# Windowed cross-attention and a product-key expert feed-forward over sixteen batches

A Trainium2 kernel in raw Bass, and a series of changes to it. Each change is traced through the code, then its result is given.

The kernel handles 16 batches in a software pipeline: in the main loop `batch(i, True, True)` runs the attention of batch i together with the feed-forward of batch i - 1, with a first batch of attention only and a last one of feed-forward only. SP issues every DMA, including the trip of the query and key parts through `q_scratch` and `k_scratch`; PE does the matmuls and most transposes, ACT most copies, `Exp` and `Tanh`, DVE the norms, top-k selection and elementwise work, and Pool two power instructions per batch. Almost every buffer is single, so `x_in`, `ctx_sb`, `y`, `c_ps` and `ffn_ps` are reused in each batch. Semaphores that count upward through all batches order the engines. Inside DVE, `link` adds one to `dve_step` and waits for it, which orders a read behind an earlier write on the same engine.

## The inputs

The reference program's inputs, by name, type and shape:

~~~text
x: float32 [16, 128, 256]
ctx_2048: float32 [16, 128, 256]
g_xattn: float32 [1]
g_ffn: float32 [1]
L0_xattn_Wq: float32 [512, 256]
L0_xattn_Wk: float32 [256, 64]
L0_xattn_Wv: float32 [256, 64]
L0_xattn_Wsk: float32 [256, 64]
L0_xattn_Wsv: float32 [256, 64]
L0_xattn_Wo: float32 [256, 256]
L0_ffn_Wq: float32 [256, 512]
L0_ffn_keys: float32 [4, 128, 2, 64]
L0_ffn_e_down: float32 [2048, 256]
L0_ffn_e_up: float32 [2048, 256]
~~~

## The kernel

This version passes the check below.

~~~python
from contextlib import ExitStack
import numpy as np
import concourse.bass as bass
from concourse import mybir
F32 = mybir.dt.float32
BF16 = mybir.dt.bfloat16
U32 = mybir.dt.uint32
ALU = mybir.AluOpType
ACT = mybir.ActivationFunctionType
AX_X = mybir.AxisListType.X
B, T, HID = 16, 128, 256
KC = HID // 128
NH, NKV, D = 32, 8, 8
NP = NH // 2
W_SSM, W_ATT = 64, 32
QB = 64
K1, K2, K3 = 128, 128, 96
KALL = K1 + K2 + K3
A3_LO = T - K3
Q_PART = [0, 0, 0, 1, 1, 2]
K_PART = [0, 1, 2, 0, 1, 0]
R_QK = len(Q_PART) * D
R_ALIBI, N_ALIBI = R_QK, 3
R_MASK = R_ALIBI + N_ALIBI
R_MAX, N_MAX = R_MASK + QB, 2
ROWS = R_MAX + N_MAX
MASKED = -1e30
FH, FK, DK, NK, E = 4, 8, 64, 128, 2048
NI1 = E // NK
NPICK = FH * FK
NG = T // 4
EPS = 1e-5
STORES = 5 * 16
QK_DMAS = len(Q_PART) * 2 * 16
M_DMAS = N_MAX * 16
NFILL = 12
def program(nc, x, ctx_t, g, wq, wk, wv, wsk, wsv, wo, fwq, keys_t, down_t, up,
            c_ident, c_krows, c_qrows, c_iota2, c_iota1, c_ranks, out):
    st = ExitStack()
    with st:
        def sb(name, shape, dt=F32):
            return st.enter_context(nc.sbuf_tensor(name, shape, dt))
        def ps(name):
            return st.enter_context(nc.psum_tensor(name, [128, 512], F32))
        def sem(name):
            return st.enter_context(nc.semaphore(name))
        wq_sb = sb("wq_sb", [128, 2 * KC, HID])
        wk_sb = sb("wk_sb", [128, 2, KC, NKV * D])
        wv_sb = sb("wv_sb", [128, 2, KC, NKV * D])
        wo_sb = sb("wo_sb", [128, 2, HID])
        fwq_sb = sb("fwq_sb", [128, KC, 2 * FH * DK])
        keys_sb = sb("keys_sb", [128, FH, NK])
        down_sb = sb("down_sb", [128, KC, E])
        up_sb = sb("up_sb", [128, NI1, HID])
        ident = sb("ident", [128, 128])
        iota2 = sb("iota2", [128, NK, NG], BF16)
        iota1 = sb("iota1", [128, 4, NI1, NG], BF16)
        ranks = sb("ranks", [128, FK])
        gates = sb("gates", [128, 2])
        half_neg = sb("half_neg", [128, 1])
        x_in = sb("x_in", [128, HID])
        x_res = sb("x_res", [128, HID])
        ctx_sb = sb("ctx_sb", [128, KC, T])
        stats = sb("stats", [128, 6])
        mv = sb("mv", [128, 2])
        var_eps = sb("var_eps", [128, 1])
        rstd = sb("rstd", [128, 1])
        xn = sb("xn", [128, HID])
        xn_t = sb("xn_t", [128, KC, T])
        qk_parts = sb("qk_parts", [128, 3, 3 * T], BF16)
        qk_rest = sb("qk_rest", [128, 3 * T])
        q_op = sb("q_op", [ROWS, NP, 2, 2 * QB], BF16)
        k_op = sb("k_op", [ROWS, NKV, KALL], BF16)
        v_sb = sb("v_sb", [128, 3, NKV, D + 1])
        m_neg = sb("m_neg", [128, NP, 2])
        mt_parts = sb("mt_parts", [2 * NP, N_MAX, 128], BF16)
        probs = sb("probs", [128, 2, 3, 512])
        rden = sb("rden", [128, 2 * NP])
        o_norm = sb("o_norm", [128, 2 * NP, D])
        o_t = sb("o_t", [128, 2, T])
        x2 = sb("x2", [128, HID])
        stats2 = sb("stats2", [128, 6])
        mv2 = sb("mv2", [128, 2])
        var_eps2 = sb("var_eps2", [128, 1])
        rstd2 = sb("rstd2", [128, 1])
        xn2 = sb("xn2", [128, HID])
        xn2_t = sb("xn2_t", [128, KC, T])
        fq_t = sb("fq_t", [128, FH, T])
        sims = sb("sims", [128, 2, FH, NK])
        top_s = sb("top_s", [128, 2, FH, FK])
        top_i = sb("top_i", [128, 2, FH, FK], U32)
        top_if = sb("top_if", [128, 2 * FH, FK])
        pair_s = sb("pair_s", [128, FH, FK, FK])
        fin_s = sb("fin_s", [128, FH, FK])
        fin_i = sb("fin_i", [128, NPICK], U32)
        rank12 = sb("rank12", [128, 2, NPICK], U32)
        hot_r = sb("hot_r", [128, 2 * NPICK, FK])
        val_r = sb("val_r", [128, 2 * NPICK, FK])
        pick_i = sb("pick_i", [128, 2, NPICK])
        beyond = sb("beyond", [128, NPICK])
        picks = sb("picks", [128, 3, NPICK])
        picks_t = sb("picks_t", [128, 3, NG])
        ib = sb("ib", [128, 2, NG], BF16)
        w_parts = sb("w_parts", [128, 3, NG], BF16)
        w_rest = sb("w_rest", [128, NG])
        hot2 = sb("hot2", [128, NK, NG], BF16)
        hot1 = sb("hot1", [128, 4 * NI1, NG], BF16)
        w_hot1 = sb("w_hot1", [128, 3, 4 * NI1, NG], BF16)
        th = sb("th", [128, 2, 512])
        hs = sb("hs", [128, NI1, T])
        act_t = sb("act_t", [128, NI1, T])
        y = sb("y", [128, HID])
        q_scratch = nc.dram_tensor("q_scratch", (3, D, NP, 2 * T), BF16, kind="Internal").ap()
        k_scratch = nc.dram_tensor("k_scratch", (3, D, NKV, KALL), BF16, kind="Internal").ap()
        score_ps = [ps("score_ps0"), ps("score_ps1")]
        o_ps = ps("o_ps")
        att_ps = ps("att_ps")
        h_ps = [ps("h_ps0"), ps("h_ps1")]
        c_ps = ps("c_ps")
        ffn_ps = ps("ffn_ps")
        coef_ps = [c_ps, h_ps[0], h_ps[1], c_ps]
        att_w_loaded = sem("att_w_loaded")
        ffn_w_loaded = sem("ffn_w_loaded")
        up_loaded = sem("up_loaded")
        x_loaded = sem("x_loaded")
        ctx_loaded = sem("ctx_loaded")
        res_loaded = sem("res_loaded")
        parts_stored = sem("parts_stored")
        operands_loaded = sem("operands_loaded")
        max_loaded = sem("max_loaded")
        out_stored = sem("out_stored")
        setup_done = sem("setup_done")
        wq_scaled = sem("wq_scaled")
        gates_ready = sem("gates_ready")
        var_ready = sem("var_ready")
        rstd_ready = sem("rstd_ready")
        xn_ready = sem("xn_ready")
        xn_transposed = sem("xn_transposed")
        xn_t_ready = sem("xn_t_ready")
        qk_projected = sem("qk_projected")
        v_projected = sem("v_projected")
        v_ready = sem("v_ready")
        first_v_ready = sem("first_v_ready")
        hi_ready = sem("hi_ready")
        rest_ready = sem("rest_ready")
        mid_ready = sem("mid_ready")
        parts_ready = sem("parts_ready")
        max_filled = sem("max_filled")
        max_taken = sem("max_taken")
        max_transposed = sem("max_transposed")
        max_split = sem("max_split")
        scores_filled = sem("scores_filled")
        exp_done = sem("exp_done")
        pv_done = sem("pv_done")
        o_normed = sem("o_normed")
        o_transposed = sem("o_transposed")
        o_t_ready = sem("o_t_ready")
        wo_done = sem("wo_done")
        x2_ready = sem("x2_ready")
        var2_ready = sem("var2_ready")
        rstd2_ready = sem("rstd2_ready")
        xn2_ready = sem("xn2_ready")
        xn2_transposed = sem("xn2_transposed")
        xn2_t_ready = sem("xn2_t_ready")
        fq_projected = sem("fq_projected")
        fq_t_ready = sem("fq_t_ready")
        sims_filled = sem("sims_filled")
        sims_ready = sem("sims_ready")
        hot2_ready = sem("hot2_ready")
        hot1_ready = sem("hot1_ready")
        h_filled = sem("h_filled")
        tanh_done = sem("tanh_done")
        hs_ready = sem("hs_ready")
        coef_filled = sem("coef_filled")
        act_ready = sem("act_ready")
        up_done = sem("up_done")
        y_ready = sem("y_ready")
        dve_step = sem("dve_step")
        block = st.enter_context(nc.Block())
        @block.sync
        def _(sp):
            def load(dst, src, s):
                sp.dma_start(dst, src).then_inc(s, 16)
            load(x_in[:, :], x[0, :, :], x_loaded)
            load(ctx_sb[:, :, :], ctx_t[0, :, :, :], ctx_loaded)
            load(ident[:, :], c_ident[:, :], att_w_loaded)
            load(wq_sb[:, :, :], wq.rearrange("(k p) n -> p k n", p=128), att_w_loaded)
            for a, (kk, vv) in enumerate(((wsk, wsv), (wk, wv))):
                load(wk_sb[:, a], kk.rearrange("(k p) n -> p k n", p=128), att_w_loaded)
                load(wv_sb[:, a], vv.rearrange("(k p) n -> p k n", p=128), att_w_loaded)
            load(k_op[R_ALIBI:ROWS, :, :], c_krows[:, :, :], att_w_loaded)
            load(q_op[R_ALIBI:R_MAX, :, :, :], c_qrows[:, :, :, :], att_w_loaded)
            load(wo_sb[:, :, :], wo[:, :, :], att_w_loaded)
            load(gates[:, :], g[:, :], att_w_loaded)
            def operands(i):
                sp.wait_ge(parts_ready, i + 1)
                load(q_scratch.rearrange("a d n t -> (d n) a t"), qk_parts[:, :, 0:2 * T], parts_stored)
                for a, lo, n, at in ((0, 0, QB, 0), (1, 0, QB, QB), (0, 0, T, K1), (1, A3_LO, K3, K1 + K2)):
                    load(k_scratch[:, :, :, at:at + n].rearrange("a d n t -> (d n) a t"),
                         qk_parts[64 * a:64 * a + 64, :, 2 * T + lo:2 * T + lo + n], parts_stored)
                sp.wait_ge(parts_stored, STORES * (i + 1))
                for r, (pq, pk) in enumerate(zip(Q_PART, K_PART)):
                    rows = slice(D * r, D * r + D)
                    load(q_op[rows, :, :, :].rearrange("r p b t -> r (p b t)"), q_scratch[pq].rearrange("d n t -> d (n t)"), operands_loaded)
                    load(k_op[rows, :, :].rearrange("r n t -> r (n t)"), k_scratch[pk].rearrange("d n t -> d (n t)"), operands_loaded)
            def prefetch(i):
                sp.wait_ge(xn_ready, i)
                load(x_in[:, :], x[i, :, :], x_loaded)
                sp.wait_ge(v_projected, i)
                load(ctx_sb[:, :, :], ctx_t[i, :, :, :], ctx_loaded)
            def residual(i):
                sp.wait_ge(x2_ready, i)
                load(x_res[:, :], x[i, :, :], res_loaded)
            def maxima(i):
                sp.wait_ge(max_split, i + 1)
                for part in range(N_MAX):
                    row = R_MAX + part
                    load(q_op[row:row + 1, :, :, :].rearrange("r p b t -> r (p b) t"), mt_parts[:, part, :], max_loaded)
            def store(j):
                sp.wait_ge(y_ready, j + 1)
                sp.dma_start(out[j, :, :], y[:, :]).then_inc(out_stored, 16)
            operands(0)
            load(fwq_sb[:, :, :], fwq.rearrange("(k p) n -> p k n", p=128), ffn_w_loaded)
            load(keys_sb[:, :, :], keys_t[:, :, :], ffn_w_loaded)
            load(ranks[:, :], c_ranks[:, :], ffn_w_loaded)
            prefetch(1)
            load(x_res[:, :], x[0, :, :], res_loaded)
            load(down_sb[:, :, :], down_t.rearrange("(k p) n -> p k n", p=128), ffn_w_loaded)
            load(iota2[:, :, :], c_iota2[:, :, :], ffn_w_loaded)
            load(iota1[:, :, :, :], c_iota1[:, :, :, :], ffn_w_loaded)
            maxima(0)
            load(up_sb[:, :, :], up.rearrange("(a p) n -> p a n", p=128), up_loaded)
            with sp.Fori(1, B - 1) as i:
                operands(i)
                prefetch(i + 1)
                residual(i)
                maxima(i)
                store(i - 1)
            operands(B - 1)
            residual(B - 1)
            maxima(B - 1)
            store(B - 2)
            store(B - 1)
            sp.wait_ge(out_stored, 16 * B)
        @block.gpsimd
        def _(pool):
            pool.memset(half_neg[:, :], -0.5).then_inc(setup_done, 1)
            pool.memset(v_sb[:, :, :, D:D + 1], 1.0).then_inc(setup_done, 1)
            pool.wait_ge(setup_done, 1)
            def norm1(i):
                pool.wait_ge(var_ready, i + 1)
                pool.tensor_tensor(rstd[:, :], var_eps[:, :], half_neg[:, :], ALU.pow).then_inc(rstd_ready, 1)
            def norm2(i):
                pool.wait_ge(var2_ready, i + 1)
                pool.tensor_tensor(rstd2[:, :], var_eps2[:, :], half_neg[:, :], ALU.pow).then_inc(rstd2_ready, 1)
            norm1(0)
            norm2(0)
            with pool.Fori(1, B) as i:
                norm1(i)
                norm2(i)
        @block.scalar
        def _(act):
            act.wait_ge(att_w_loaded, 10 * 16)
            nc.scalar.mul(wq_sb[:, :, :], wq_sb[:, :, :], float(D) ** -0.5).then_inc(wq_scaled, 1)
            nc.scalar.activation(gates[:, :], gates[:, :], ACT.Tanh).then_inc(gates_ready, 1)
            act.wait_ge(setup_done, 2)
            def att_head(i):
                act.wait_ge(xn_transposed, i + 1)
                nc.scalar.copy(xn_t[:, :, :], att_ps[:, 0:KC * T].rearrange("p (k t) -> p k t", t=T)).then_inc(xn_t_ready, 1)
            def att_parts(i):
                act.wait_ge(qk_projected, i + 1)
                act.wait_ge(parts_stored, STORES * i)
                blocks = "p (h b q) -> p b h q"
                nc.scalar.copy(qk_parts[:, 0, 0:2 * T].rearrange("p (b h q) -> p b h q", b=2, h=2),
                               score_ps[0][:, 0:2 * T].rearrange(blocks, h=2, b=2))
                nc.scalar.copy(qk_parts[:, 0, 2 * T:3 * T], score_ps[0][:, 2 * T:3 * T]).then_inc(hi_ready, 1)
                act.wait_ge(v_projected, i + 1)
                v = score_ps[1][:, 0:3 * NKV * D].rearrange("p (n h d) -> p n h d", n=3, d=D)
                nc.scalar.copy(v_sb[:, 1, :, 0:D], v[:, 1])
                nc.scalar.copy(v_sb[0:K3, 2, :, 0:D], v[0:K3, 2]).then_inc(v_ready, 1)
                act.wait_ge(rest_ready, i + 1)
                nc.scalar.copy(qk_parts[:, 1, :], qk_rest[:, :]).then_inc(mid_ready, 1)
            def ffn_head(j):
                act.wait_ge(xn2_transposed, j + 1)
                nc.scalar.copy(xn2_t[:, :, :], ffn_ps[:, 0:KC * T].rearrange("p (k t) -> p k t", t=T)).then_inc(xn2_t_ready, 1)
            def ffn_sims(j):
                act.wait_ge(fq_projected, j + 1)
                nc.scalar.copy(fq_t[:, :, :], c_ps[:, :].rearrange("p (h t) -> p h t", t=T)).then_inc(fq_t_ready, 1)
                act.wait_ge(sims_filled, j + 1)
                for half in range(2):
                    nc.scalar.copy(sims[:, half], h_ps[half][:, :].rearrange("p (h n) -> p h n", n=NK)).then_inc(sims_ready, 1)
            def tanhs(j):
                for c in range(4):
                    act.wait_ge(h_filled, 4 * j + c + 1)
                    nc.scalar.activation(th[:, c % 2, :], h_ps[c % 2][:, :], ACT.Tanh, scale=0.5).then_inc(tanh_done, 1)
            def exps(i):
                for c in range(4):
                    act.wait_ge(pv_done, 4 * i + c - 1 if c else 4 * i)
                    for s in range(3):
                        n = 3 * c + s
                        keys = K3 if s == 2 else 128
                        act.wait_ge(scores_filled, NFILL * i + n + 1)
                        nc.scalar.activation(probs[0:keys, c % 2, s, :], score_ps[n % 2][0:keys, :], ACT.Exp).then_inc(exp_done, 1)
            def att_tail(i):
                act.wait_ge(o_transposed, i + 1)
                src = att_ps[:, 0:2 * 128].rearrange("p (b h q) -> p h b q", b=2, h=2)
                nc.scalar.copy(o_t[:, :, :].rearrange("p h (b q) -> p h b q", b=2), src).then_inc(o_t_ready, 1)
            att_head(0)
            att_parts(0)
            exps(0)
            att_tail(0)
            with act.Fori(1, B) as i:
                att_head(i)
                ffn_head(i - 1)
                att_parts(i)
                ffn_sims(i - 1)
                tanhs(i - 1)
                exps(i)
                att_tail(i)
            ffn_head(B - 1)
            ffn_sims(B - 1)
            tanhs(B - 1)
        @block.vector
        def _(dve):
            v = nc.vector
            steps = {"n": 0}
            def link(ins):
                steps["n"] += 1
                ins.then_inc(dve_step, 1)
                dve.wait_ge(dve_step, steps["n"])
            def restart():
                dve.sem_clear(dve_step)
                steps["n"] = 0
            def norm(src, stats, mv, var_eps, rstd, xn, var_sem, rstd_sem, i):
                link(v.bn_stats(stats[:, :], src))
                link(v.bn_aggr(mv[:, :], stats[:, :]))
                v.tensor_scalar_add(var_eps[:, :], mv[:, 1:2], EPS).then_inc(var_sem, 1)
                dve.wait_ge(rstd_sem, i + 1)
                return v.tensor_scalar(xn[:, :], src, mv[:, 0:1], rstd[:, 0:1], ALU.subtract, ALU.mult)
            def att_head(i):
                dve.wait_ge(x_loaded, 16 * i + 16)
                dve.wait_ge(xn_transposed, i)
                norm(x_in[:, :], stats, mv, var_eps, rstd, xn, var_ready, rstd_ready, i).then_inc(xn_ready, 1)
            def att_parts(i):
                dve.wait_ge(hi_ready, i + 1)
                blocks, put = "p (h b q) -> p b h q", "p (b h q) -> p b h q"
                v.tensor_tensor(qk_rest[:, 0:2 * T].rearrange(put, b=2, h=2), score_ps[0][:, 0:2 * T].rearrange(blocks, h=2, b=2),
                                qk_parts[:, 0, 0:2 * T].rearrange(put, b=2, h=2), ALU.subtract)
                v.tensor_tensor(qk_rest[:, 2 * T:3 * T], score_ps[0][:, 2 * T:3 * T], qk_parts[:, 0, 2 * T:3 * T],
                                ALU.subtract).then_inc(rest_ready, 1)
                dve.wait_ge(mid_ready, i + 1)
                v.tensor_tensor(qk_parts[:, 2, :], qk_rest[:, :], qk_parts[:, 1, :], ALU.subtract).then_inc(parts_ready, 1)
            def first_v(upper):
                r = slice(64 * upper, 64 * upper + 64)
                src = score_ps[1][r, (1 - upper) * NKV * D:(2 - upper) * NKV * D]
                v.tensor_copy(v_sb[r, 0, :, 0:D], src.rearrange("p (h d) -> p h d", d=D)).then_inc(first_v_ready, 1)
            def top(j, att):
                for half in range(2):
                    dve.wait_ge(sims_ready, 2 * j + half + 1)
                    if att:
                        first_v(half)
                    for h in range(FH):
                        last = v.max(top_s[:, half, h], sims[:, half, h])
                link(last)
                for half in range(2):
                    for h in range(FH):
                        last = v.max_index(top_i[:, half, h], top_s[:, half, h], sims[:, half, h])
                link(v.tensor_tensor(pair_s[:, :, :, :], top_s[:, 0].unsqueeze(3).broadcast_to([128, FH, FK, FK]),
                                     top_s[:, 1].unsqueeze(2).broadcast_to([128, FH, FK, FK]), ALU.add))
                v.tensor_copy(top_if[:, :, :], top_i[:, :, :, :].rearrange("p a h k -> p (a h) k"))
                for h in range(FH):
                    last = v.max(fin_s[:, h], pair_s[:, h].rearrange("p a b -> p (a b)"))
                link(last)
                for h in range(FH):
                    last = v.max_index(fin_i[:, h * FK:(h + 1) * FK], fin_s[:, h], pair_s[:, h].rearrange("p a b -> p (a b)"))
                link(last)
                v.tensor_scalar(rank12[:, 0, :], fin_i[:, :], 3, None, ALU.logical_shift_right)
                link(v.tensor_scalar(rank12[:, 1, :], fin_i[:, :], FK - 1, None, ALU.bitwise_and))
                link(v.tensor_tensor(hot_r[:, :, :],
                                     rank12[:, :, :].rearrange("p a n -> p (a n)").unsqueeze(2).broadcast_to([128, 2 * NPICK, FK]),
                                     ranks[:, :].unsqueeze(1).broadcast_to([128, 2 * NPICK, FK]), ALU.is_equal))
                link(v.tensor_tensor(val_r[:, :, :].rearrange("p (a k) r -> p a k r", k=FK),
                                     hot_r[:, :, :].rearrange("p (a k) r -> p a k r", k=FK),
                                     top_if[:, :, :].unsqueeze(2).broadcast_to([128, 2 * FH, FK, FK]), ALU.mult))
                link(v.tensor_reduce(pick_i[:, :, :].rearrange("p a n -> p (a n)"), val_r[:, :, :], AX_X, ALU.add))
                v.tensor_scalar(beyond[:, :], pick_i[:, 0, :], float(NI1), float(NK - 1), ALU.is_ge, ALU.mult)
                v.tensor_scalar(picks[:, 0, :], pick_i[:, 0, :], float(NI1 - 1), None, ALU.min)
                link(v.tensor_scalar(picks[:, 2, :], fin_s[:, :, :].rearrange("p h k -> p (h k)"), 0.0, 0.5, ALU.max, ALU.mult))
                link(v.tensor_tensor(picks[:, 1, :], pick_i[:, 1, :], beyond[:, :], ALU.max))
                link(v.transpose(picks_t[:, :, :].rearrange("p a g -> p (a g)"), picks[:, :, :].rearrange("p a n -> p (a n)")))
                v.tensor_copy(ib[:, :, :], picks_t[:, 0:2, :])
                link(v.tensor_copy(w_parts[:, 0, :], picks_t[:, 2, :]))
                link(v.tensor_tensor(w_rest[:, :], picks_t[:, 2, :], w_parts[:, 0, :], ALU.subtract))
                v.tensor_tensor(hot2[:, :, :], iota2[:, :, :], ib[:, 1, :].unsqueeze(1).broadcast_to([128, NK, NG]),
                                ALU.is_equal).then_inc(hot2_ready, 1)
                link(v.tensor_copy(w_parts[:, 1, :], w_rest[:, :]))
                v.tensor_tensor(hot1[:, :, :], iota1[:, :, :, :].rearrange("p j a g -> p (j a) g"),
                                ib[:, 0, :].unsqueeze(1).broadcast_to([128, 4 * NI1, NG]), ALU.is_equal)
                link(v.tensor_tensor(w_parts[:, 2, :], w_rest[:, :], w_parts[:, 1, :], ALU.subtract))
                for part in range(3):
                    v.tensor_tensor(w_hot1[:, part], hot1[:, :, :],
                                    w_parts[:, part, :].unsqueeze(1).broadcast_to([128, 4 * NI1, NG]), ALU.mult).then_inc(hot1_ready, 1)
            def hidden(j, c):
                dve.wait_ge(tanh_done, 4 * j + c + 1)
                v.scalar_tensor_tensor(out=hs[:, 4 * c:4 * c + 4, :].rearrange("p a t -> p (a t)"), in0=th[:, c % 2, :],
                                       scalar=1.0, in1=h_ps[c % 2][:, :], op0=ALU.add, op1=ALU.mult).then_inc(hs_ready, 1)
            def maxima(i, n):
                dve.wait_ge(max_filled, NFILL * i + n + 1)
                bank = score_ps[n % 2]
                if n < 4:
                    dst, src = m_neg[:, 4 * n:4 * n + 4, 0], bank[:, :].rearrange("p (a k) -> p a k", k=K1)
                else:
                    m = n - 4
                    dst = m_neg[:, 2 * m:2 * m + 2, 1]
                    src = bank[:, 0:2 * (K2 + K3)].rearrange("p (a k) -> p a k", k=K2 + K3)
                v.tensor_reduce(dst, src, AX_X, ALU.max, negate=True).then_inc(max_taken, 1)
            def max_parts(i):
                dve.wait_ge(max_transposed, i + 1)
                dve.wait_ge(max_loaded, M_DMAS * i)
                mt = att_ps[0:2 * NP, 2 * T:3 * T]
                link(v.tensor_copy(mt_parts[:, 0, :], mt))
                v.tensor_tensor(mt_parts[:, 1, :], mt, mt_parts[:, 0, :], ALU.subtract).then_inc(max_split, 1)
            def activations(j):
                for c in range(4):
                    dve.wait_ge(coef_filled, 4 * j + c + 1)
                    if c == 0:
                        dve.wait_ge(hs_ready, 4 * j + 4)
                    gs = slice(c * 8, c * 8 + 8)
                    view = "p a (j g) -> p g j a"
                    v.tensor_tensor(act_t[:, :, :].rearrange(view, j=4)[:, gs],
                                    coef_ps[c][:, :].rearrange("p (g j a) -> p g j a", j=4, a=NI1),
                                    hs[:, :, :].rearrange(view, j=4)[:, gs], ALU.mult).then_inc(act_ready, 1)
            def ffn_tail(j):
                dve.wait_ge(up_done, j + 1)
                dve.wait_ge(out_stored, 16 * j)
                v.scalar_tensor_tensor(out=y[:, :], in0=ffn_ps[:, HID:2 * HID], scalar=gates[:, 1:2], in1=x2[:, :],
                                       op0=ALU.mult, op1=ALU.add).then_inc(y_ready, 1)
            def att_tail(i):
                dve.wait_ge(pv_done, 4 * i + 4)
                o = o_ps[:, 0:2 * NP * (D + 1)].rearrange("p (n d) -> p n d", d=D + 1)
                link(v.reciprocal(rden[:, :], o[:, :, D]))
                v.tensor_tensor(o_norm[:, :, :], o[:, :, 0:D], rden[:, :].unsqueeze(2).broadcast_to([128, 2 * NP, D]),
                                ALU.mult).then_inc(o_normed, 1)
                dve.wait_ge(wo_done, i + 1)
                dve.wait_ge(res_loaded, 16 * i + 16)
                v.scalar_tensor_tensor(out=x2[:, :], in0=att_ps[:, HID:2 * HID], scalar=gates[:, 0:1], in1=x_res[:, :],
                                       op0=ALU.mult, op1=ALU.add).then_inc(x2_ready, 1)
                dve.wait_ge(x2_ready, i + 1)
                dve.wait_ge(xn2_transposed, i)
                norm(x2[:, :], stats2, mv2, var_eps2, rstd2, xn2, var2_ready, rstd2_ready, i).then_inc(xn2_ready, 1)
            def batch(i, att, ffn):
                j = i - 1
                if att:
                    att_head(i)
                    att_parts(i)
                    dve.wait_ge(v_projected, i + 1)
                    if not ffn:
                        first_v(0)
                        first_v(1)
                if ffn:
                    top(j, att)
                for c in range(4):
                    if ffn:
                        hidden(j, c)
                    if att:
                        for n in range(3 * c, 3 * c + 3):
                            maxima(i, n)
                if att:
                    max_parts(i)
                if ffn:
                    activations(j)
                    ffn_tail(j)
                if att:
                    att_tail(i)
            dve.wait_ge(gates_ready, 1)
            batch(0, True, False)
            with dve.Fori(1, B) as i:
                restart()
                dve.wait_ge(ffn_w_loaded, 6 * 16)
                batch(i, True, True)
            restart()
            batch(B, False, True)
        @block.tensor
        def _(pe):
            mm = nc.tensor.matmul
            def att_head(i):
                pe.wait_ge(xn_ready, i + 1)
                pe.wait_ge(o_t_ready, i)
                for k in range(KC):
                    last = nc.tensor.transpose(att_ps[:, k * T:(k + 1) * T], xn[:, k * 128:(k + 1) * 128], ident[:, :])
                last.then_inc(xn_transposed, 1)
            def ffn_head(j):
                pe.wait_ge(xn2_ready, j + 1)
                for k in range(KC):
                    last = nc.tensor.transpose(ffn_ps[:, k * T:(k + 1) * T], xn2[:, k * 128:(k + 1) * 128], ident[:, :])
                last.then_inc(xn2_transposed, 1)
            def project(i):
                pe.wait_ge(ctx_loaded, 16 * i + 16)
                pe.wait_ge(xn_t_ready, i + 1)
                pe.wait_ge(exp_done, NFILL * i)
                src = [ctx_sb, xn_t]
                for c in range(2):
                    for k in range(2 * KC):
                        mm(score_ps[0][:, c * T:(c + 1) * T], wq_sb[:, k, c * 128:(c + 1) * 128],
                           src[k // KC][:, k % KC, :], start=(k == 0), stop=(k == 2 * KC - 1))
                for a in range(2):
                    for k in range(KC):
                        last = mm(score_ps[0][64 * a:64 * a + 64, 2 * T:3 * T], wk_sb[:, a, k, :], src[a][:, k, :],
                                  start=(k == 0), stop=(k == KC - 1))
                last.then_inc(qk_projected, 1)
                n = NKV * D
                for slot, a, rows, lo, m in ((0, 1, 64, 0, 64), (1, 0, 0, 0, T), (2, 1, 0, A3_LO, K3)):
                    for k in range(KC):
                        last = mm(score_ps[1][rows:rows + m, slot * n:(slot + 1) * n], src[a][:, k, lo:lo + m],
                                  wv_sb[:, a, k, :], start=(k == 0), stop=(k == KC - 1))
                last.then_inc(v_projected, 1)
            def sub_keys(j):
                pe.wait_ge(xn2_t_ready, j + 1)
                pe.wait_ge(act_ready, 4 * j)
                for h in range(FH):
                    for k in range(KC):
                        last = mm(c_ps[:, h * T:(h + 1) * T], fwq_sb[:, k, h * 128:(h + 1) * 128], xn2_t[:, k, :],
                                  start=(k == 0), stop=(k == KC - 1))
                last.then_inc(fq_projected, 1)
                pe.wait_ge(fq_t_ready, j + 1)
                for h in range(FH):
                    for half in range(2):
                        r = slice(64 * half, 64 * half + 64)
                        last = mm(h_ps[half][:, h * NK:(h + 1) * NK], fq_t[r, h, :], keys_sb[r, h, :], start=True, stop=True)
                last.then_inc(sims_filled, 1)
            def hidden(j, c):
                if c < 2:
                    pe.wait_ge(sims_ready, 2 * j + c + 1)
                else:
                    pe.wait_ge(hs_ready, 4 * j + c - 1)
                for a in range(4):
                    for k in range(KC):
                        at = (4 * c + a) * NK
                        last = mm(h_ps[c % 2][:, a * T:(a + 1) * T], down_sb[:, k, at:at + NK], xn2_t[:, k, :],
                                  start=(k == 0), stop=(k == KC - 1))
                last.then_inc(h_filled, 1)
            def max_scores(i, n):
                if n == 0:
                    pe.wait_ge(operands_loaded, QK_DMAS * (i + 1))
                    pe.wait_ge(rest_ready, i + 1)
                elif n == 1:
                    pe.wait_ge(v_ready, i + 1)
                    pe.wait_ge(first_v_ready, 2 * i + 2)
                else:
                    pe.wait_ge(max_taken, NFILL * i + n - 1)
                qb = 0 if n < 4 else 1
                pairs = range(4 * n, 4 * n + 4) if n < 4 else range(2 * (n - 4), 2 * (n - 4) + 2)
                lo, width = (0, K1) if qb == 0 else (K1, K2 + K3)
                for at, p in enumerate(pairs):
                    last = mm(score_ps[n % 2][:, at * width:(at + 1) * width],
                              q_op[0:R_MAX, p, qb, :],
                              k_op[0:R_MAX, p // 2, lo:lo + width], start=True, stop=True)
                last.then_inc(max_filled, 1)
            def transpose_max(i):
                pe.wait_ge(max_taken, NFILL * i + NFILL)
                pe.wait_ge(x2_ready, i)
                nc.tensor.transpose(att_ps[0:2 * NP, 2 * T:3 * T], m_neg[:, :, :].rearrange("p n b -> p (n b)"),
                                    ident[:, :]).then_inc(max_transposed, 1)
            def coefficients(j, c):
                if c == 0:
                    pe.wait_ge(hot2_ready, j + 1)
                    pe.wait_ge(hot1_ready, 3 * j + 3)
                elif c < 3:
                    pe.wait_ge(hs_ready, 4 * j + 2 + c)
                else:
                    pe.wait_ge(act_ready, 4 * j + 1)
                for gi in range(8):
                    gg = 8 * c + gi
                    for part in range(3):
                        last = mm(coef_ps[c][:, gi * 64:(gi + 1) * 64], hot2[:, :, gg], w_hot1[:, part, :, gg],
                                  start=(part == 0), stop=(part == 2))
                last.then_inc(coef_filled, 1)
            def scores(i, c, s):
                n = 3 * c + s
                if n == 0:
                    pe.wait_ge(max_loaded, M_DMAS * (i + 1))
                if n >= 2:
                    pe.wait_ge(exp_done, NFILL * i + n - 1)
                bank = score_ps[n % 2]
                for at in range(2):
                    kv = 2 * c + (at if s == 2 else s)
                    tile = 2 if s == 2 else at
                    qb = 0 if tile == 0 else 1
                    lo, keys = ((0, K1), (K1, K2), (K1 + K2, K3))[tile]
                    last = mm(bank[0:keys, at * 256:(at + 1) * 256], k_op[:, kv, lo:lo + keys],
                              q_op[:, 2 * kv:2 * kv + 2, qb, :], start=True, stop=True)
                last.then_inc(scores_filled, 1)
            def times_v(i, c):
                pe.wait_ge(exp_done, NFILL * i + 3 * c + 3)
                if c == 0:
                    pe.wait_ge(o_normed, i)
                for h in range(2):
                    kv = 2 * c + h
                    for pair in range(2):
                        p = 2 * kv + pair
                        cols = slice(pair * 128, pair * 128 + 128)
                        cols2 = slice(256 + pair * 128, 256 + pair * 128 + 128)
                        cols3 = slice(h * 256 + pair * 128, h * 256 + pair * 128 + 128)
                        w = D + 1
                        o0, o1 = o_ps[:, p * w:(p + 1) * w], o_ps[:, (NP + p) * w:(NP + p + 1) * w]
                        mm(o0, probs[:, c % 2, h, cols], v_sb[:, 0, kv, :], start=True, stop=True)
                        mm(o1, probs[:, c % 2, h, cols2], v_sb[:, 1, kv, :], start=True, stop=False)
                        last = mm(o1, probs[0:K3, c % 2, 2, cols3], v_sb[0:K3, 2, kv, :], start=False, stop=True)
                last.then_inc(pv_done, 1)
            def up_project(j, a):
                if a == 0:
                    pe.wait_ge(act_ready, 4 * j + 4)
                    pe.wait_ge(y_ready, j)
                last = mm(ffn_ps[:, HID:2 * HID], act_t[:, a, :], up_sb[:, a, :], start=(a == 0), stop=(a == NI1 - 1))
                if a == NI1 - 1:
                    last.then_inc(up_done, 1)
            def att_tail(i):
                pe.wait_ge(o_normed, i + 1)
                for qb in range(2):
                    last = nc.tensor.transpose(att_ps[:, qb * 128:(qb + 1) * 128],
                                               o_norm[:, qb * NP:(qb + 1) * NP, :].rearrange("p n d -> p (n d)"), ident[:, :])
                last.then_inc(o_transposed, 1)
                pe.wait_ge(o_t_ready, i + 1)
                for h in range(2):
                    last = mm(att_ps[:, HID:2 * HID], o_t[:, h, :], wo_sb[:, h, :], start=(h == 0), stop=(h == 1))
                last.then_inc(wo_done, 1)
            def batch(i, att, ffn):
                j = i - 1
                if att:
                    att_head(i)
                if ffn:
                    ffn_head(j)
                if att:
                    project(i)
                if ffn:
                    sub_keys(j)
                for c in range(4):
                    if ffn:
                        hidden(j, c)
                    if att:
                        for n in range(3 * c, 3 * c + 3):
                            max_scores(i, n)
                if att:
                    transpose_max(i)
                if ffn:
                    for c in range(4):
                        coefficients(j, c)
                for c in range(4):
                    if att:
                        for s in range(3):
                            scores(i, c, s)
                    if ffn:
                        for a in range(4 * c, 4 * c + 4):
                            up_project(j, a)
                    if att and c:
                        times_v(i, c - 1)
                if att:
                    times_v(i, 3)
                    att_tail(i)
            pe.wait_ge(att_w_loaded, 10 * 16)
            pe.wait_ge(wq_scaled, 1)
            pe.wait_ge(setup_done, 2)
            batch(0, True, False)
            pe.wait_ge(ffn_w_loaded, 6 * 16)
            pe.wait_ge(up_loaded, 16)
            with pe.Fori(1, B) as i:
                batch(i, True, True)
            batch(B, False, True)
def constants():
    import ml_dtypes
    bf = ml_dtypes.bfloat16
    keys = np.concatenate([np.arange(QB), np.arange(QB), np.arange(T), np.arange(A3_LO, T)])
    window = np.concatenate([np.full(QB, W_SSM), np.full(QB, W_ATT), np.full(K2, W_SSM), np.full(K3, W_ATT)])
    first = np.concatenate([np.zeros(K1), np.full(K2 + K3, QB)])
    delta = first[None, :] + np.arange(QB)[:, None] - keys[None, :]
    krows = np.concatenate([
        np.broadcast_to(keys, (N_ALIBI, KALL)),
        np.where((delta >= 0) & (delta < window[None, :]), 0.0, MASKED),
        np.ones((N_MAX, KALL)),
    ])
    krows = np.broadcast_to(krows[:, None, :], (ROWS - R_ALIBI, NKV, KALL)).astype(bf)
    slope = np.power(np.float32(2.0), (-8.0 * np.arange(NH, dtype=np.float32) / NH).astype(np.float32)).astype(np.float32)
    rest, parts = slope, []
    for _ in range(N_ALIBI):
        parts.append(rest.astype(bf))
        rest = rest - parts[-1].astype(np.float32)
    qrows = np.zeros((R_MAX - R_ALIBI, NP, 2, 2, QB), bf)
    qrows[:N_ALIBI] = np.stack(parts).reshape(N_ALIBI, NP, 1, 2, 1)
    qrows[N_ALIBI:] = np.eye(QB)[:, None, None, None, :]
    qrows = qrows.reshape(R_MAX - R_ALIBI, NP, 2, 2 * QB)
    iota2 = np.broadcast_to(np.arange(NK)[None, :, None], (128, NK, NG)).astype(bf)
    own = np.arange(128)[:, None] // 32 == np.arange(4)[None, :]
    iota1 = np.where(own[:, :, None], np.arange(NI1)[None, None, :], -1)
    iota1 = np.broadcast_to(iota1[..., None], (128, 4, NI1, NG)).astype(bf)
    return {
        "c_ident": np.eye(128, dtype=np.float32), "c_krows": krows, "c_qrows": qrows,
        "c_iota2": iota2, "c_iota1": iota1,
        "c_ranks": np.broadcast_to(np.arange(FK, dtype=np.float32), (128, FK)),
    }
def kernel(x, ctx_2048, g_xattn, g_ffn, L0_xattn_Wq, L0_xattn_Wk, L0_xattn_Wv, L0_xattn_Wsk, L0_xattn_Wsv,
           L0_xattn_Wo, L0_ffn_Wq, L0_ffn_keys, L0_ffn_e_down, L0_ffn_e_up):
    import concourse.bacc as bacc
    from concourse.bass_utils import run_bass_kernel_spmd
    a = np.asarray
    arrays = {
        "x": a(x),
        "ctx_t": a(ctx_2048).transpose(0, 2, 1).reshape(B, KC, 128, T).transpose(0, 2, 1, 3),
        "g": np.broadcast_to(np.concatenate([a(g_xattn), a(g_ffn)]), (128, 2)),
        "wq": a(L0_xattn_Wq).reshape(2 * HID, NP, 2, D).transpose(0, 2, 3, 1).reshape(2 * HID, HID),
        "wk": a(L0_xattn_Wk).reshape(HID, NKV, D).transpose(0, 2, 1).reshape(HID, NKV * D),
        "wv": a(L0_xattn_Wv),
        "wsk": a(L0_xattn_Wsk).reshape(HID, NKV, D).transpose(0, 2, 1).reshape(HID, NKV * D),
        "wsv": a(L0_xattn_Wsv),
        "wo": a(L0_xattn_Wo).reshape(NP, 2, D, HID).transpose(0, 2, 1, 3).reshape(128, 2, HID),
        "fwq": a(L0_ffn_Wq),
        "keys_t": a(L0_ffn_keys).transpose(2, 3, 0, 1).reshape(2 * DK, FH, NK),
        "down_t": a(L0_ffn_e_down).T, "up": a(L0_ffn_e_up),
        **constants(),
    }
    nc = bacc.Bacc("TRN2", target_bir_lowering=False, num_devices=1)
    aps = []
    for name, v in arrays.items():
        arrays[name] = v = np.ascontiguousarray(v)
        aps.append(nc.dram_tensor(name, v.shape, mybir.dt.from_np(v.dtype), kind="ExternalInput").ap())
    aps.append(nc.dram_tensor("out", (B, T, HID), F32, kind="ExternalOutput").ap())
    program(nc, *aps)
    r = run_bass_kernel_spmd(nc, [arrays], core_ids=[0])
    return r.results[0]["out"]
~~~

## The check

Each version is built for the chip and then run in the instruction-level simulator with its race detector on. The run must end, and the outputs must be finite and agree with the reference within bounds. A version can fail by a data race (a PSUM bank conflict among them), a semaphore race, a deadlock, NaN or inf, wrong values, a read of memory that it has not written, or a refusal by the build. The simulator fills memory that was never written with NaN and refuses most reads of bytes that still belong to an earlier tile.

## Change 1, to the kernel above

~~~diff
--- before.py
+++ after.py
@@ -365,9 +365,9 @@
                 for half in range(2):
                     for h in range(FH):
                         last = v.max_index(top_i[:, half, h], top_s[:, half, h], sims[:, half, h])
-                link(v.tensor_tensor(pair_s[:, :, :, :], top_s[:, 0].unsqueeze(3).broadcast_to([128, FH, FK, FK]),
-                                     top_s[:, 1].unsqueeze(2).broadcast_to([128, FH, FK, FK]), ALU.add))
-                v.tensor_copy(top_if[:, :, :], top_i[:, :, :, :].rearrange("p a h k -> p (a h) k"))
+                v.tensor_tensor(pair_s[:, :, :, :], top_s[:, 0].unsqueeze(3).broadcast_to([128, FH, FK, FK]),
+                                top_s[:, 1].unsqueeze(2).broadcast_to([128, FH, FK, FK]), ALU.add)
+                link(v.tensor_copy(top_if[:, :, :], top_i[:, :, :, :].rearrange("p a h k -> p (a h) k")))
                 for h in range(FH):
                     last = v.max(fin_s[:, h], pair_s[:, h].rearrange("p a b -> p (a b)"))
                 link(last)
@@ -390,12 +390,12 @@
                 link(v.transpose(picks_t[:, :, :].rearrange("p a g -> p (a g)"), picks[:, :, :].rearrange("p a n -> p (a n)")))
                 v.tensor_copy(ib[:, :, :], picks_t[:, 0:2, :])
                 link(v.tensor_copy(w_parts[:, 0, :], picks_t[:, 2, :]))
-                link(v.tensor_tensor(w_rest[:, :], picks_t[:, 2, :], w_parts[:, 0, :], ALU.subtract))
+                v.tensor_tensor(w_rest[:, :], picks_t[:, 2, :], w_parts[:, 0, :], ALU.subtract)
                 v.tensor_tensor(hot2[:, :, :], iota2[:, :, :], ib[:, 1, :].unsqueeze(1).broadcast_to([128, NK, NG]),
                                 ALU.is_equal).then_inc(hot2_ready, 1)
+                link(v.tensor_tensor(hot1[:, :, :], iota1[:, :, :, :].rearrange("p j a g -> p (j a) g"),
+                                     ib[:, 0, :].unsqueeze(1).broadcast_to([128, 4 * NI1, NG]), ALU.is_equal))
                 link(v.tensor_copy(w_parts[:, 1, :], w_rest[:, :]))
-                v.tensor_tensor(hot1[:, :, :], iota1[:, :, :, :].rearrange("p j a g -> p (j a) g"),
-                                ib[:, 0, :].unsqueeze(1).broadcast_to([128, 4 * NI1, NG]), ALU.is_equal)
                 link(v.tensor_tensor(w_parts[:, 2, :], w_rest[:, :], w_parts[:, 1, :], ALU.subtract))
                 for part in range(3):
                     v.tensor_tensor(w_hot1[:, part], hot1[:, :, :],
~~~

In `top`, the step waits after the `pair_s` add and after the `w_rest` subtract are dropped, and waits are placed after the `top_if` copy and after `hot1`, which moves ahead of the second `w_parts` copy. Two things are to be checked: whether `pair_s` is fully written before `v.max` reads it, and whether `w_rest` is fully written before the copy into `w_parts[:, 1, :]` reads it.

The `pair_s` add stands directly before the `top_if` copy on DVE's strict FIFO queue. `link` makes DVE wait for the copy's increment of `dve_step`, which comes behind the add, so `v.max` reads a finished `pair_s`. The `w_rest` subtract is followed by `hot2` and `hot1`, and the link on `hot1` covers it before the copy into `w_parts[:, 1, :]`. Both places hold.

The input of the `top_if` copy remains. In batch 1 `restart()` zeroes the count, `norm` links twice, and the last `v.max` into `top_s` links a third time. Then come 2 × 4 unlinked `v.max_index` writes of `top_i`, the unlinked add, and the copy, which reads all of `top_i`. DVE's newest wait is for step 3, ahead of all eight writes.

The Trainium skill, "VectorE: DVE Perf Modes", says the drain does not make a same-engine read-after-write safe. It also reports that one intervening op, here the add, removes the stale read, so a chip may escape harm; by the check's rule the read of `top_i` is a data race.

Verdict: it fails with a data race.

Result: the version failed with a data race.

~~~text
RaceCondition: Single-core race (core 0)
READ(top_i) without proper synchronization with prior op WRITE(top_i) which is DVE instruction #48, but this READ is only synchronized with DVE instructions through #47.
Prior Instruction I-491 : DVE MaxIndex wait:S[dve_step]>=3 out=[dt.uint32@top_i_set:[[64, 128], [1, 8]]] in=[dt.float32@top_s_set:[[64, 128], [1, 8]], dt.float32@sims_set:[[1024, 128], [1, 128]]] 
Current Instruction I-500 : DVE TensorCopy out=[dt.float32@top_if_set:[[64, 128], [1, 64]]] in=[dt.uint32@top_i_set:[[64, 128], [1, 64]]]  update:S[dve_step]++1
~~~

## Change 2, to the kernel above

~~~diff
--- before.py
+++ after.py
@@ -193,7 +193,12 @@
             load(wo_sb[:, :, :], wo[:, :, :], att_w_loaded)
             load(gates[:, :], g[:, :], att_w_loaded)
             def operands(i):
+                scores_before, loads_before = NFILL * i, QK_DMAS * i
+                if not isinstance(i, int):
+                    scores_before, loads_before = sp.snap(scores_before), sp.snap(loads_before)
                 sp.wait_ge(parts_ready, i + 1)
+                sp.wait_ge(scores_filled, scores_before)
+                sp.wait_ge(operands_loaded, loads_before)
                 load(q_scratch.rearrange("a d n t -> (d n) a t"), qk_parts[:, :, 0:2 * T], parts_stored)
                 for a, lo, n, at in ((0, 0, QB, 0), (1, 0, QB, QB), (0, 0, T, K1), (1, A3_LO, K3, K1 + K2)):
                     load(k_scratch[:, :, :, at:at + n].rearrange("a d n t -> (d n) a t"),
@@ -365,9 +370,9 @@
                 for half in range(2):
                     for h in range(FH):
                         last = v.max_index(top_i[:, half, h], top_s[:, half, h], sims[:, half, h])
-                link(v.tensor_tensor(pair_s[:, :, :, :], top_s[:, 0].unsqueeze(3).broadcast_to([128, FH, FK, FK]),
-                                     top_s[:, 1].unsqueeze(2).broadcast_to([128, FH, FK, FK]), ALU.add))
-                v.tensor_copy(top_if[:, :, :], top_i[:, :, :, :].rearrange("p a h k -> p (a h) k"))
+                v.tensor_tensor(pair_s[:, :, :, :], top_s[:, 0].unsqueeze(3).broadcast_to([128, FH, FK, FK]),
+                                top_s[:, 1].unsqueeze(2).broadcast_to([128, FH, FK, FK]), ALU.add)
+                link(v.tensor_copy(top_if[:, :, :], top_i[:, :, :, :].rearrange("p a h k -> p (a h) k")))
                 for h in range(FH):
                     last = v.max(fin_s[:, h], pair_s[:, h].rearrange("p a b -> p (a b)"))
                 link(last)
@@ -390,12 +395,12 @@
                 link(v.transpose(picks_t[:, :, :].rearrange("p a g -> p (a g)"), picks[:, :, :].rearrange("p a n -> p (a n)")))
                 v.tensor_copy(ib[:, :, :], picks_t[:, 0:2, :])
                 link(v.tensor_copy(w_parts[:, 0, :], picks_t[:, 2, :]))
-                link(v.tensor_tensor(w_rest[:, :], picks_t[:, 2, :], w_parts[:, 0, :], ALU.subtract))
+                v.tensor_tensor(w_rest[:, :], picks_t[:, 2, :], w_parts[:, 0, :], ALU.subtract)
                 v.tensor_tensor(hot2[:, :, :], iota2[:, :, :], ib[:, 1, :].unsqueeze(1).broadcast_to([128, NK, NG]),
                                 ALU.is_equal).then_inc(hot2_ready, 1)
+                link(v.tensor_tensor(hot1[:, :, :], iota1[:, :, :, :].rearrange("p j a g -> p (j a) g"),
+                                     ib[:, 0, :].unsqueeze(1).broadcast_to([128, 4 * NI1, NG]), ALU.is_equal))
                 link(v.tensor_copy(w_parts[:, 1, :], w_rest[:, :]))
-                v.tensor_tensor(hot1[:, :, :], iota1[:, :, :, :].rearrange("p j a g -> p (j a) g"),
-                                ib[:, 0, :].unsqueeze(1).broadcast_to([128, 4 * NI1, NG]), ALU.is_equal)
                 link(v.tensor_tensor(w_parts[:, 2, :], w_rest[:, :], w_parts[:, 1, :], ALU.subtract))
                 for part in range(3):
                     v.tensor_tensor(w_hot1[:, part], hot1[:, :, :],
~~~

`operands` gains waits on `scores_filled` and `operands_loaded`, with counts snapped inside the loop, and two step waits in `top` move to later instructions. Two things are to be checked: whether the two snapped counts can be built and are always reached before `operands` must proceed, and whether the moved waits still cover `pair_s` and `w_rest` before `v.max` and the `w_parts[:, 1, :]` copy read them.

`operands(0)` and `operands(B - 1)` pass Python ints; inside `sp.Fori(1, B - 1)` the two products go through `sp.snap`, which makes values of them on the engine that waits. `scores` adds 12 to `scores_filled` per batch, so `NFILL * i` is complete after batch i - 1, which needs `maxima(i - 1)`, already issued by SP. `operands(i - 1)` issued 12 loads of 16, which is 192, or `QK_DMAS`. Both waits pass.

On DVE's FIFO queue the `pair_s` add precedes the linked `top_if` copy, and the `w_rest` subtract precedes the linked `hot1`. Each moved wait covers its buffer before `v.max` and the `w_parts[:, 1, :]` copy.

The `top_if` copy itself reads `top_i`. In batch 1 the last wait before it is the third `link`, on the final `v.max` into `top_s`. The eight `v.max_index` writes of `top_i` follow that wait, and the add after them has no link. On a chip one intervening op is measured to remove such a stale read; the check requires a semaphore, so this read is a data race.

Verdict: it fails with a data race.

Result: the version failed with a data race.

~~~text
RaceCondition: Single-core race (core 0)
READ(top_i) without proper synchronization with prior op WRITE(top_i) which is DVE instruction #48, but this READ is only synchronized with DVE instructions through #47.
Prior Instruction I-501 : DVE MaxIndex wait:S[dve_step]>=3 out=[dt.uint32@top_i_set:[[64, 128], [1, 8]]] in=[dt.float32@top_s_set:[[64, 128], [1, 8]], dt.float32@sims_set:[[1024, 128], [1, 128]]] 
Current Instruction I-510 : DVE TensorCopy out=[dt.float32@top_if_set:[[64, 128], [1, 64]]] in=[dt.uint32@top_i_set:[[64, 128], [1, 64]]]  update:S[dve_step]++1
~~~

## Change 3, to the kernel above

~~~diff
--- before.py
+++ after.py
@@ -194,6 +194,8 @@
             load(gates[:, :], g[:, :], att_w_loaded)
             def operands(i):
                 sp.wait_ge(parts_ready, i + 1)
+                sp.wait_ge(scores_filled, NFILL * i)
+                sp.wait_ge(operands_loaded, QK_DMAS * i)
                 load(q_scratch.rearrange("a d n t -> (d n) a t"), qk_parts[:, :, 0:2 * T], parts_stored)
                 for a, lo, n, at in ((0, 0, QB, 0), (1, 0, QB, QB), (0, 0, T, K1), (1, A3_LO, K3, K1 + K2)):
                     load(k_scratch[:, :, :, at:at + n].rearrange("a d n t -> (d n) a t"),
@@ -276,6 +278,8 @@
                 nc.scalar.copy(qk_parts[:, 0, 2 * T:3 * T], score_ps[0][:, 2 * T:3 * T]).then_inc(hi_ready, 1)
                 act.wait_ge(v_projected, i + 1)
                 v = score_ps[1][:, 0:3 * NKV * D].rearrange("p (n h d) -> p n h d", n=3, d=D)
+                nc.scalar.copy(v_sb[0:64, 0, :, 0:D], v[0:64, 1])
+                nc.scalar.copy(v_sb[64:128, 0, :, 0:D], v[64:128, 0])
                 nc.scalar.copy(v_sb[:, 1, :, 0:D], v[:, 1])
                 nc.scalar.copy(v_sb[0:K3, 2, :, 0:D], v[0:K3, 2]).then_inc(v_ready, 1)
                 act.wait_ge(rest_ready, i + 1)
@@ -350,24 +354,19 @@
                                 ALU.subtract).then_inc(rest_ready, 1)
                 dve.wait_ge(mid_ready, i + 1)
                 v.tensor_tensor(qk_parts[:, 2, :], qk_rest[:, :], qk_parts[:, 1, :], ALU.subtract).then_inc(parts_ready, 1)
-            def first_v(upper):
-                r = slice(64 * upper, 64 * upper + 64)
-                src = score_ps[1][r, (1 - upper) * NKV * D:(2 - upper) * NKV * D]
-                v.tensor_copy(v_sb[r, 0, :, 0:D], src.rearrange("p (h d) -> p h d", d=D)).then_inc(first_v_ready, 1)
-            def top(j, att):
+            def top(j):
                 for half in range(2):
                     dve.wait_ge(sims_ready, 2 * j + half + 1)
-                    if att:
-                        first_v(half)
+                    dve.wait_ge(gates_ready, 1)
                     for h in range(FH):
                         last = v.max(top_s[:, half, h], sims[:, half, h])
                 link(last)
                 for half in range(2):
                     for h in range(FH):
                         last = v.max_index(top_i[:, half, h], top_s[:, half, h], sims[:, half, h])
-                link(v.tensor_tensor(pair_s[:, :, :, :], top_s[:, 0].unsqueeze(3).broadcast_to([128, FH, FK, FK]),
-                                     top_s[:, 1].unsqueeze(2).broadcast_to([128, FH, FK, FK]), ALU.add))
-                v.tensor_copy(top_if[:, :, :], top_i[:, :, :, :].rearrange("p a h k -> p (a h) k"))
+                v.tensor_tensor(pair_s[:, :, :, :], top_s[:, 0].unsqueeze(3).broadcast_to([128, FH, FK, FK]),
+                                top_s[:, 1].unsqueeze(2).broadcast_to([128, FH, FK, FK]), ALU.add)
+                link(v.tensor_copy(top_if[:, :, :], top_i[:, :, :, :].rearrange("p a h k -> p (a h) k")))
                 for h in range(FH):
                     last = v.max(fin_s[:, h], pair_s[:, h].rearrange("p a b -> p (a b)"))
                 link(last)
@@ -390,12 +389,12 @@
                 link(v.transpose(picks_t[:, :, :].rearrange("p a g -> p (a g)"), picks[:, :, :].rearrange("p a n -> p (a n)")))
                 v.tensor_copy(ib[:, :, :], picks_t[:, 0:2, :])
                 link(v.tensor_copy(w_parts[:, 0, :], picks_t[:, 2, :]))
-                link(v.tensor_tensor(w_rest[:, :], picks_t[:, 2, :], w_parts[:, 0, :], ALU.subtract))
+                v.tensor_tensor(w_rest[:, :], picks_t[:, 2, :], w_parts[:, 0, :], ALU.subtract)
                 v.tensor_tensor(hot2[:, :, :], iota2[:, :, :], ib[:, 1, :].unsqueeze(1).broadcast_to([128, NK, NG]),
                                 ALU.is_equal).then_inc(hot2_ready, 1)
+                link(v.tensor_tensor(hot1[:, :, :], iota1[:, :, :, :].rearrange("p j a g -> p (j a) g"),
+                                     ib[:, 0, :].unsqueeze(1).broadcast_to([128, 4 * NI1, NG]), ALU.is_equal))
                 link(v.tensor_copy(w_parts[:, 1, :], w_rest[:, :]))
-                v.tensor_tensor(hot1[:, :, :], iota1[:, :, :, :].rearrange("p j a g -> p (j a) g"),
-                                ib[:, 0, :].unsqueeze(1).broadcast_to([128, 4 * NI1, NG]), ALU.is_equal)
                 link(v.tensor_tensor(w_parts[:, 2, :], w_rest[:, :], w_parts[:, 1, :], ALU.subtract))
                 for part in range(3):
                     v.tensor_tensor(w_hot1[:, part], hot1[:, :, :],
@@ -453,12 +452,8 @@
                 if att:
                     att_head(i)
                     att_parts(i)
-                    dve.wait_ge(v_projected, i + 1)
-                    if not ffn:
-                        first_v(0)
-                        first_v(1)
                 if ffn:
-                    top(j, att)
+                    top(j)
                 for c in range(4):
                     if ffn:
                         hidden(j, c)
@@ -545,7 +540,6 @@
                     pe.wait_ge(rest_ready, i + 1)
                 elif n == 1:
                     pe.wait_ge(v_ready, i + 1)
-                    pe.wait_ge(first_v_ready, 2 * i + 2)
                 else:
                     pe.wait_ge(max_taken, NFILL * i + n - 1)
                 qb = 0 if n < 4 else 1
~~~

The `first_v` copies move from DVE to ACT's `att_parts`, `operands` gains two waits, and step waits in `top` move. Two things are to be checked: whether the waits on `NFILL * i` and `QK_DMAS * i` in `operands` can be built on the loop index and are reached, and whether ACT's `v_sb` slot 0 copies are ordered against `times_v` and the next write of `score_ps[1]`.

`NFILL * i` and `QK_DMAS * i` are loop expressions of the same form as `STORES * (i + 1)`, already waited for in `operands`. PE adds 12 to `scores_filled` per batch, and batch i - 1's scores precede `project(i)`, which `parts_ready` depends on. `operands(i - 1)` issued 12 × 16 = 192 counts. Both are reached.

ACT's slot 0 copies precede the copy that raises `v_ready`, on a FIFO queue. `max_scores(i, 1)`, the next writer of `score_ps[1]`, waits for `v_ready` at i + 1, and `times_v(i, c)` stands behind it on PE. `times_v(i - 1, c)` finished reading `v_sb` before `v_projected` rose, since matmuls complete in program order (the Trainium skill, "TensorE: Matmul & The Clock Gate").

In `top`, the third `link` of batch 1 follows the last `v.max` into `top_s`. Eight `v.max_index` writes of `top_i` come next, then the unlinked `pair_s` add, then the `top_if` copy reading `top_i`. No wait separates those writes from that read. The intervening add may spare a chip; under the check's semaphore rule it is a data race.

Verdict: it fails with a data race.

Result: the version failed with a data race.

~~~text
RaceCondition: Single-core race (core 0)
READ(top_i) without proper synchronization with prior op WRITE(top_i) which is DVE instruction #44, but this READ is only synchronized with DVE instructions through #43.
Prior Instruction I-501 : DVE MaxIndex wait:S[dve_step]>=3 out=[dt.uint32@top_i_set:[[64, 128], [1, 8]]] in=[dt.float32@top_s_set:[[64, 128], [1, 8]], dt.float32@sims_set:[[1024, 128], [1, 128]]] 
Current Instruction I-510 : DVE TensorCopy out=[dt.float32@top_if_set:[[64, 128], [1, 64]]] in=[dt.uint32@top_i_set:[[64, 128], [1, 64]]]  update:S[dve_step]++1
~~~

## Change 4, to the kernel above

~~~diff
--- before.py
+++ after.py
@@ -232,16 +232,15 @@
             load(up_sb[:, :, :], up.rearrange("(a p) n -> p a n", p=128), up_loaded)
             with sp.Fori(1, B - 1) as i:
                 operands(i)
-                prefetch(i + 1)
                 residual(i)
                 maxima(i)
                 store(i - 1)
+                prefetch(i + 1)
             operands(B - 1)
             residual(B - 1)
             maxima(B - 1)
             store(B - 2)
             store(B - 1)
-            sp.wait_ge(out_stored, 16 * B)
         @block.gpsimd
         def _(pool):
             pool.memset(half_neg[:, :], -0.5).then_inc(setup_done, 1)
@@ -432,7 +431,6 @@
                                     hs[:, :, :].rearrange(view, j=4)[:, gs], ALU.mult).then_inc(act_ready, 1)
             def ffn_tail(j):
                 dve.wait_ge(up_done, j + 1)
-                dve.wait_ge(out_stored, 16 * j)
                 v.scalar_tensor_tensor(out=y[:, :], in0=ffn_ps[:, HID:2 * HID], scalar=gates[:, 1:2], in1=x2[:, :],
                                        op0=ALU.mult, op1=ALU.add).then_inc(y_ready, 1)
             def att_tail(i):
@@ -469,6 +467,8 @@
                     max_parts(i)
                 if ffn:
                     activations(j)
+                    if not att:
+                        dve.wait_ge(out_stored, 16 * j)
                     ffn_tail(j)
                 if att:
                     att_tail(i)
@@ -516,7 +516,6 @@
                 last.then_inc(v_projected, 1)
             def sub_keys(j):
                 pe.wait_ge(xn2_t_ready, j + 1)
-                pe.wait_ge(act_ready, 4 * j)
                 for h in range(FH):
                     for k in range(KC):
                         last = mm(c_ps[:, h * T:(h + 1) * T], fwq_sb[:, k, h * 128:(h + 1) * 128], xn2_t[:, k, :],
@@ -610,7 +609,6 @@
             def up_project(j, a):
                 if a == 0:
                     pe.wait_ge(act_ready, 4 * j + 4)
-                    pe.wait_ge(y_ready, j)
                 last = mm(ffn_ps[:, HID:2 * HID], act_t[:, a, :], up_sb[:, a, :], start=(a == 0), stop=(a == NI1 - 1))
                 if a == NI1 - 1:
                     last.then_inc(up_done, 1)
~~~

`prefetch` moves behind `store` in the loop, the closing `out_stored` wait goes, `ffn_tail`'s wait is kept only for the last batch, and two PE waits are removed. Two things are to be checked: whether the final `store` is sure to have landed in `out` when the program ends, and whether each `store(j - 1)` has finished reading `y` before `ffn_tail(j)` overwrites it.

SP's last instruction is the DMA of `store(B - 1)`, which raises `out_stored` from 240 to 256 as its data lands. SP waits for nothing behind it. The one wait left on `out_stored` is DVE's `dve.wait_ge(out_stored, 16 * j)` with j = 15, for 240. It stands before `ffn_tail(15)`, whose `y_ready` increment is what lets that last store start. No engine waits for 256.

For `y`, j = 1 to 14, `store(j - 1)` precedes `operands(j + 1)` on SP. The store and the 128-partition transfer to `q_scratch` each use all 16 DMA engines. The Trainium skill, "DMA: Bandwidth & Descriptors", states that when a later descriptor in one engine's queue completes, an earlier one has finished reading. SP waits for `parts_stored` before it loads operands that batch j + 1's `maxima` on DVE depend on, so `ffn_tail(j)` follows the read. At j = 15 DVE's wait covers `store(14)`.

The end of the program is what breaks: the last 16 increments of `out_stored` are ordered before no engine's end, a semaphore race.

Verdict: it fails with a semaphore race.

Result: the version failed with a semaphore race.

~~~text
SemaphoreRace: The program ends on core 0 but no engine of the core is ordered after these semaphore increments. Wait for each on core 0 before the program ends (a plain Pool drain also waits for Pool's own DMAs):
  semaphore $109 out_stored: SP (I-180) (incremented it to 256)
~~~

## Change 5, to the kernel above

This one passes the check and is taken as given; later changes start from it.

~~~diff
--- before.py
+++ after.py
@@ -219,6 +219,7 @@
             def store(j):
                 sp.wait_ge(y_ready, j + 1)
                 sp.dma_start(out[j, :, :], y[:, :]).then_inc(out_stored, 16)
+                sp.wait_ge(out_stored, 16 * j + 16)
             operands(0)
             load(fwq_sb[:, :, :], fwq.rearrange("(k p) n -> p k n", p=128), ffn_w_loaded)
             load(keys_sb[:, :, :], keys_t[:, :, :], ffn_w_loaded)
@@ -232,16 +233,15 @@
             load(up_sb[:, :, :], up.rearrange("(a p) n -> p a n", p=128), up_loaded)
             with sp.Fori(1, B - 1) as i:
                 operands(i)
-                prefetch(i + 1)
                 residual(i)
                 maxima(i)
                 store(i - 1)
+                prefetch(i + 1)
             operands(B - 1)
             residual(B - 1)
             maxima(B - 1)
             store(B - 2)
             store(B - 1)
-            sp.wait_ge(out_stored, 16 * B)
         @block.gpsimd
         def _(pool):
             pool.memset(half_neg[:, :], -0.5).then_inc(setup_done, 1)
@@ -432,7 +432,6 @@
                                     hs[:, :, :].rearrange(view, j=4)[:, gs], ALU.mult).then_inc(act_ready, 1)
             def ffn_tail(j):
                 dve.wait_ge(up_done, j + 1)
-                dve.wait_ge(out_stored, 16 * j)
                 v.scalar_tensor_tensor(out=y[:, :], in0=ffn_ps[:, HID:2 * HID], scalar=gates[:, 1:2], in1=x2[:, :],
                                        op0=ALU.mult, op1=ALU.add).then_inc(y_ready, 1)
             def att_tail(i):
@@ -469,6 +468,8 @@
                     max_parts(i)
                 if ffn:
                     activations(j)
+                    if not att:
+                        dve.wait_ge(out_stored, 16 * j)
                     ffn_tail(j)
                 if att:
                     att_tail(i)
@@ -516,7 +517,6 @@
                 last.then_inc(v_projected, 1)
             def sub_keys(j):
                 pe.wait_ge(xn2_t_ready, j + 1)
-                pe.wait_ge(act_ready, 4 * j)
                 for h in range(FH):
                     for k in range(KC):
                         last = mm(c_ps[:, h * T:(h + 1) * T], fwq_sb[:, k, h * 128:(h + 1) * 128], xn2_t[:, k, :],
@@ -610,7 +610,6 @@
             def up_project(j, a):
                 if a == 0:
                     pe.wait_ge(act_ready, 4 * j + 4)
-                    pe.wait_ge(y_ready, j)
                 last = mm(ffn_ps[:, HID:2 * HID], act_t[:, a, :], up_sb[:, a, :], start=(a == 0), stop=(a == NI1 - 1))
                 if a == NI1 - 1:
                     last.then_inc(up_done, 1)
~~~

## Change 6, on top of change 5

~~~diff
--- before.py
+++ after.py
@@ -233,6 +233,7 @@
             load(up_sb[:, :, :], up.rearrange("(a p) n -> p a n", p=128), up_loaded)
             with sp.Fori(1, B - 1) as i:
                 operands(i)
+                prefetch(i + 1)
                 residual(i)
                 maxima(i)
                 store(i - 1)
@@ -468,8 +469,6 @@
                     max_parts(i)
                 if ffn:
                     activations(j)
-                    if not att:
-                        dve.wait_ge(out_stored, 16 * j)
                     ffn_tail(j)
                 if att:
                     att_tail(i)
~~~

A `prefetch(i + 1)` call is added after `operands(i)`, with the call after `store(i - 1)` left in place, and the last batch's DVE wait on `out_stored` is removed. Two things are to be checked: whether `x_loaded` and `ctx_loaded` counts still mean no load of `x_in` or `ctx_sb` is in flight when they are read, and whether `store(B - 2)` finishes reading `y` before `ffn_tail(B - 1)` writes it.

`x_in` is loaded for batches 0 and 1 before the loop, so `x_loaded` comes to 32. Iteration 1 then calls `prefetch(2)` twice: the call after `operands(1)` brings it to 48, and the call after `store(0)` to 64. `att_head(2)` waits for 16 × 2 + 16 = 48, which the first call meets. The second call's guard, `xn_ready` at 2, asks only for batch 1's norm. SP issues it after `store(0)`, while DVE goes from `ffn_tail(0)` through `att_tail(1)` into `att_head(2)`.

So `bn_stats` of batch 2 reads `x_in` with the second load unordered, a data race. That load repeats `x[2]`, but the count now runs one load ahead: `att_head(3)` waits for 64, which the repeat supplies without `x[3]`. `ctx_loaded` runs ahead equally, though `project(2)` reads `ctx_sb` only after batch 2's norm.

`y` carries a second fault: `store(14)` is issued after the loop, and nothing orders `ffn_tail(15)` behind it. That arises in the final batch, long after the `x_in` read of batch 2.

Verdict: it fails with a data race.

Result: the version failed with a data race.

~~~text
RaceCondition: Single-core race (core 0)
READ(x_in) without proper synchronization with prior op WRITE(x_in) that updates x_loaded to 64, but this READ only waited on x_loaded >= 48. The prior op is SDMA packets on HWDGE queue of SP (qSPDynamicHW) engines 0,1,2,3,4,5,6,7,8,9,10,11,12,13,14,15 (#64 on engine 0).
Prior Instruction I-157 :  SP DMACopy wait:S[xn_ready]>=R[SP_tmp_103] out=[dt.float32@x_in_set:[[256, 128], [1, 256]], R64[SP_bcreg0_lo:SP_bcreg0_hi]] in=[dt.float32@x_set:R[SP_tmp_129][[256, 128], [1, 256]], R64[SP_bcreg0_lo:SP_bcreg0_hi]] queue=qSPDynamicHW mode=Copy oob_is_err=True cce_op=AluOpType.bypass single_packet=False ant_dge_precooked=True  update:S[x_loaded]+=16
[cut]
~~~
